# A change to a kernel

A Trainium2 kernel in raw Bass. Each change is traced through the code before it is run; then its result is given, and at the end why.

## The inputs

From the reference program:

~~~python
kernel_name = 'mk_adj_preln_d1_adj_r2_369c6d'
~~~

The reference program's inputs, by name, type and shape:

~~~text
x: float32 [64, 128, 128]
adj: float32 [64, 128, 128]
L0_gnn_w_se: float32 [3, 128]
L0_gnn_b_se: float32 [3]
L0_gnn_conv1_w: float32 [128, 128, 1]
L0_gnn_bn1_g: float32 [128]
L0_gnn_bn1_b: float32 [128]
L0_gnn_bn1_m: float32 [128]
L0_gnn_bn1_v: float32 [128]
L0_gnn_conv2_w: float32 [128, 128, 17]
L0_gnn_bn2_g: float32 [128]
L0_gnn_bn2_b: float32 [128]
L0_gnn_bn2_m: float32 [128]
L0_gnn_bn2_v: float32 [128]
L0_gnn_w_msg: float32 [128, 128]
L0_gnn_b_msg: float32 [128]
L0_gnn_w_ih: float32 [384, 256]
L0_gnn_b_ih: float32 [384]
L0_gnn_w_hh: float32 [384, 128]
L0_gnn_b_hh: float32 [384]
~~~

## The kernel

This version passes the check below. Parts that the changes do not touch are left out, as marked.

~~~python
from contextlib import ExitStack
import concourse.bass as bass
from concourse import mybir
F32 = mybir.dt.float32
F32R = mybir.dt.float32r
ALU = mybir.AluOpType
ACT = mybir.ActivationFunctionType
P = 128
NB = 64
GB = 8
CB = 4
NCH = GB // CB
NG = NB // GB
CW = CB * P
GW = GB * P
TAPS = 17
EPS = 1e-5
CPAD, UPAD, VPAD = P + 8, P // 2 + 4, P // 4 + 4
HALF, QUART = P // 2, P // 4
ORDER = "bac"
LEN1 = {"a": (TAPS + 1) // 2, "b": (TAPS + 1) // 2, "c": TAPS // 2}
def sub_taps():
    at, out = 0, []
# ... lines 24 to 29 left out
SUBS, NT = sub_taps()
CONV1, MSG = NT, NT + 1
def IH(gate, part):
    return NT + 2 + 2 * gate + part
def HH(gate):
    return NT + 8 + gate
SE = NT + 11
NBLK = NT + 12
R, Z, N = 0, 1, 2
Z_BANK = (6, 2)
S_ROWS = (0, 32, 64)
SK = 67
(G1, B1, M1, V1, G2, B2, M2, V2, BIR, BIZ, BIN, BHR, BHZ, BHN,
 SC1, SC2, C1B, C2B, HR, HZ, HN, T1, T2) = range(23)
def gnn_kernel(nc, x, adj, w_se, b_se, conv1_w, bn1_g, bn1_b, bn1_m, bn1_v, conv2_w, bn2_g, bn2_b,
               bn2_m, bn2_v, w_msg, b_msg, w_ih, b_ih, w_hh, b_hh, out):
    ctx = ExitStack()
    with ctx:
        def sb(name, shape, dt=F32):
            return ctx.enter_context(nc.sbuf_tensor(name, shape, dt))
        def sem(name):
            return ctx.enter_context(nc.semaphore(name))
        ident = sb("ident", [P, P])
        par = sb("par", [P, 24])
        se_b = sb("se_b", [SK, 1])
        wt_hi = sb("wt_hi", [P, NBLK, P], F32R)
        wt_lo = sb("wt_lo", [P, NBLK, P], F32R)
        bm_raw = sb("bm_raw", [33, P])
        bm_hi = sb("bm_hi", [33, P], F32R)
        bm = sb("bm", [33, CB, P], F32R)
        ones = sb("ones", [33, P], F32R)
        xin = sb("xin", [P, NCH, CB, P])
        xres = sb("xres", [P, NCH, CB, P])
        outb = sb("outb", [P, NCH, CB, P])
# ... lines 64 to 67 left out
        neg_half = sb("neg_half", [P, GB])
# ... lines 69 to 73 left out
        cp = sb("cp", [P, GB, CPAD])
# ... lines 75 to 77 left out
        v_hi = sb("v_hi", [P, 9, GB, VPAD], F32R)
        v_lo = sb("v_lo", [P, 9, GB, VPAD], F32R)
# ... lines 80 to 85 left out
        left = sb("left", [SK, GB, P])
        right = sb("right", [SK, GB, P])
        msg = sb("msg", [P, GB, P])
        aff_t = sb("aff_t", [P, GB, P])
        wt_msg = sb("wt_msg", [P, P])
# ... lines 91 to 94 left out
        def cut(width, which):
            a = spans[which]
            spans[which] += width
            assert spans[which] <= 9216
            return scratch[:, a:a + width]
        w2 = cut(P * TAPS, 0).rearrange("p (c k) -> p c k", k=TAPS)
        f1 = {u: cut(LEN1[u] * P, 0).rearrange("p (k c) -> p k c", c=P) for u in ORDER}
        fs = {u: cut((LEN1[u] + 1) // 2 * P, 0).rearrange("p (k c) -> p k c", c=P) for u in ORDER}
        w1_raw, msg_raw, se_raw = cut(P, 0), cut(P, 0), cut(P, 0)
        ih_raw = cut(6 * P, 0).rearrange("p (g k c) -> p g k c", g=3, k=2)
        hh_raw = cut(3 * P, 0).rearrange("p (g c) -> p g c", g=3)
# ... lines 106 to 112 left out
        gz = [cut(CW, 1) for _ in range(NCH)]
        gw = [cut(CW, 1) for _ in range(NCH)]
        bank = [ctx.enter_context(nc.psum_tensor(f"bank{i}", [P, CW], F32)) for i in range(8)]
        w_landed, c2_landed, par_landed = sem("w_landed"), sem("c2_landed"), sem("par_landed")
        x_landed = [sem(f"x_landed{c}") for c in range(NCH)]
        xres_landed = [sem(f"xres_landed{c}") for c in range(NCH)]
        mask_landed = sem("mask_landed")
        out_stored = [sem(f"out_stored{c}") for c in range(NCH)]
        pool_set, pool_par, ident_ready = sem("pool_set"), sem("pool_par"), sem("ident_ready")
        dve_set, dve_w, wt_ps, wt_hi_ready, wt_lo_ready = (
            sem("dve_set"), sem("dve_w"), sem("wt_ps"), sem("wt_hi_ready"), sem("wt_lo_ready"))
        stats_ready, mv_ready, rstd_ready, vpe_ready, hn_ready = (
            sem("stats_ready"), sem("mv_ready"), sem("rstd_ready"), sem("vpe_ready"), sem("hn_ready"))
        ht_ps, h_used, hf_ready, h_hi_ready, h_lo_ready, hf2_ready = (
            sem("ht_ps"), sem("h_used"), sem("hf_ready"), sem("h_hi_ready"), sem("h_lo_ready"), sem("hf2_ready"))
        conv1_ps, c_ready, u_ready, t_ready, v_hi_ready, v_lob_ready, v_loac_ready = (
            sem("conv1_ps"), sem("c_ready"), sem("u_ready"), sem("t_ready"), sem("v_hi_ready"),
            sem("v_lob_ready"), sem("v_loac_ready"))
# ... lines 131 to 133 left out
        s_ps, s_ready, sq_ready, dist_ps, e_ready, a_ready = (
            sem("s_ps"), sem("s_ready"), sem("sq_ready"), sem("dist_ps"),
            sem("e_ready"), sem("a_ready"))
        at_ps, at_ready, msg_ps, msg_ready = sem("at_ps"), sem("at_ready"), sem("msg_ps"), sem("msg_ready")
        nmp_ps, n_hi_ready, n_lo_ready = sem("nmp_ps"), sem("n_hi_ready"), sem("n_lo_ready")
        ghn_ps, r_ps, gin_ps, z_ps, ghn_ready, r_ready, z_ready = (
            sem("ghn_ps"), sem("r_ps"), sem("gin_ps"), sem("z_ps"), sem("ghn_ready"), sem("r_ready"),
# ... lines 141 to 144 left out
        x_v = x.rearrange("(k b) n d -> k n b d", b=CB)
        out_v = out.rearrange("(k b) n d -> k n b d", b=CB)
        adj_v = adj.rearrange("(g b) n m -> g n b m", b=GB)
        blocks = []
        for u in ORDER:
            n = LEN1[u]
            for v in ORDER:
                if v == "b":
                    blocks += [fs[u][:, i, :] for i in range((n + 1) // 2)]
                elif v == "a":
                    blocks += [f1[u][:, 2 * i, :] for i in range((n + 1) // 2)]
                else:
                    blocks += [f1[u][:, 2 * i + 1, :] for i in range(n // 2)]
        blocks += [w1_raw, msg_raw] + [ih_raw[:, g, k, :] for g in range(3) for k in range(2)]
        blocks += [hh_raw[:, g, :] for g in range(3)] + [se_raw]
        assert len(blocks) == NBLK
        lots = [list(range(i, min(i + CB, NBLK))) for i in range(NT, NBLK, CB)]
        lots += [list(range(i, min(i + CB, NT))) for i in range(0, NT, CB)]
        plain = -(-(NBLK - NT) // CB)
        def vec(a):
            return a.rearrange("(p a) -> p a", a=1)
        def v_src(q):
            u, v = ORDER[q // 3], ORDER[q % 3]
            if v != "b":
                return vt[:, 2 * (q // 3) + (v == "c"), :, :]
            return u_view(u, -1, 1 + QUART, 1)
# ... lines 171 to 178 left out
        def _(sp):
            def load_x(g, c):
                sp.dma_start(xin[:, c], x_v[NCH * g + c]).then_inc(x_landed[c], 16)
            def load_mask(g):
                sp.dma_start(mask, adj_v[g]).then_inc(mask_landed, 16)
            for c in range(NCH):
                load_x(0, c)
            sp.dma_start(w2, conv2_w).then_inc(c2_landed, 16)
            for i, p in enumerate((bn1_g, bn1_b, bn1_m, bn1_v, bn2_g, bn2_b, bn2_m, bn2_v)):
                sp.dma_start(par[:, i:i + 1], vec(p)).then_inc(par_landed, 16)
            for i in range(3):
                sp.dma_start(par[:, BIR + i:BIR + i + 1], vec(b_ih[i * P:(i + 1) * P])).then_inc(par_landed, 16)
                sp.dma_start(par[:, BHR + i:BHR + i + 1], vec(b_hh[i * P:(i + 1) * P])).then_inc(par_landed, 16)
            sp.wait_ge(pool_set, 3)
            for r in S_ROWS:
                sp.dma_start(se_raw[r:r + 3, :], w_se).then_inc(w_landed, 16)
                sp.dma_start(se_b[r:r + 3, :], vec(b_se)).then_inc(w_landed, 16)
            for r in (0, 32):
                sp.dma_start(bm_raw[r:r + 1, :], b_msg.rearrange("(a d) -> a d", a=1)).then_inc(w_landed, 16)
            sp.wait_ge(wt_lo_ready, len(lots))
            load_mask(0)
            sp.wait_ge(hn_ready, NCH)
            for c in range(NCH):
                load_x(1, c)
            def body(g, ahead, ahead2):
                for c in range(NCH):
                    previous(sp, out_ready, NCH * g)
                    sp.dma_start(xres[:, c], x_v[NCH * g + c]).then_inc(xres_landed[c], 16)
                if ahead:
                    sp.wait_ge(a_ready, NCH * g + NCH)
                    load_mask(g + 1)
                if ahead2:
                    sp.wait_ge(hn_ready, NCH * g + 2 * NCH)
                    for c in range(NCH):
                        load_x(g + 2, c)
                for c in range(NCH):
                    sp.wait_ge(out_ready, NCH * g + c + 1)
                    sp.dma_start(out_v[NCH * g + c], outb[:, c]).then_inc(out_stored[c], 16)
            body(0, True, True)
            with sp.Fori(1, NG - 2) as g:
                body(g, True, True)
            body(NG - 2, True, False)
            body(NG - 1, False, False)
            for c in range(NCH):
                sp.wait_ge(out_stored[c], 16 * NG)
        @block.gpsimd
        def _(pool):
            pool.memset(se_raw, 0.0).then_inc(pool_set, 1)
            pool.memset(se_b[:], 0.0).then_inc(pool_set, 1)
            pool.memset(bm_raw[:], 0.0).then_inc(pool_set, 1)
            pool.memset(ident[:], 0.0).then_inc(pool_set, 1)
            pool.memset(neg_half[:], -0.5).then_inc(pool_set, 1)
            pool.wait_ge(pool_set, 5)
            pool.affine_select(out=ident[:], in_=ident[:], compare_op=ALU.not_equal, fill=1.0, base=0,
                               pattern=[[-1, P]], channel_multiplier=1).then_inc(ident_ready, 1)
            def ln_scale(n):
                pool.wait_ge(vpe_ready, n)
                pool.tensor_tensor(rstd[:], vpe[:], neg_half[:], ALU.pow).then_inc(rstd_ready, 1)
            ln_scale(1)
            pool.wait_ge(par_landed, 14 * 16)
            for n, (g_, b_, m_, v_, sc, cb, t) in enumerate(((G1, B1, M1, V1, SC1, C1B, T1),
                                                             (G2, B2, M2, V2, SC2, C2B, T2))):
                col = lambda i: par[:, i:i + 1]
                pool.tensor_scalar(col(t), col(v_), EPS, None, ALU.add).then_inc(pool_par, 1)
                pool.wait_ge(pool_par, 5 * n + 1)
                pool.tensor_tensor(col(sc), col(t), neg_half[:, 0:1], ALU.pow).then_inc(pool_par, 1)
                pool.wait_ge(pool_par, 5 * n + 2)
                pool.tensor_tensor(col(sc), col(sc), col(g_), ALU.mult).then_inc(pool_par, 1)
                pool.wait_ge(pool_par, 5 * n + 3)
                pool.tensor_tensor(col(cb), col(m_), col(sc), ALU.mult).then_inc(pool_par, 1)
                pool.wait_ge(pool_par, 5 * n + 4)
                pool.tensor_tensor(col(cb), col(b_), col(cb), ALU.subtract).then_inc(pool_par, 1)
            def level1(g):
                pool.wait_ge(c_ready, NCH * g + NCH)
                previous(pool, t_ready, 6 * g)
                previous(pool, v_hi_ready, 9 * g)
# ... lines 255 to 263 left out
            def body(g, ahead):
                level1(g)
                for q in range(3, 6):
                    v_low(g, q)
                for c in range(NCH):
                    cs = slice(c * CB, (c + 1) * CB)
                    pool.wait_ge(e_ready, NCH * g + c + 1)
                    if c == 0:
                        pool.wait_ge(mask_landed, 16 * g + 16)
                    pool.tensor_tensor(aff[:, cs, :], aff[:, cs, :], mask[:, cs, :],
                                       ALU.mult).then_inc(a_ready, 1)
                for q in range(6, 9):
                    v_low(g, q)
                if ahead:
                    ln_scale(g + 2)
                pool.wait_ge(m_ready, 6 * g + 2)
                hv = hf[:].rearrange("p (b j t) -> p b j t", j=HALF, t=2)
                previous(pool, y_ready, 2 * g)
                pool.tensor_tensor(pa, hv[:, :, :, 0], mb[:], ALU.add).then_inc(p_ready, 1)
                pool.tensor_tensor(pc, hv[:, :, :, 1], mb[:], ALU.add).then_inc(p_ready, 1)
                for c in range(NCH):
                    pool.wait_ge(cand_ready, NCH * g + c + 1)
                    previous(pool, ot_ps, NCH * g)
                    pool.tensor_tensor(gw[c], hf2[:, c * CW:(c + 1) * CW], gn[c],
                                       ALU.subtract).then_inc(diff_ready, 1)
# ... lines 289 to 291 left out
            body(NG - 1, False)
        @block.scalar
        def _(act):
            act.dma_start(w1_raw, conv1_w.rearrange("o c k -> o (c k)")).then_inc(w_landed, 16)
            act.dma_start(msg_raw, w_msg).then_inc(w_landed, 16)
            act.dma_start(ih_raw, w_ih.rearrange("(g p) (k c) -> p g k c", g=3, k=2)).then_inc(w_landed, 16)
            act.dma_start(hh_raw, w_hh.rearrange("(g p) c -> p g c", g=3)).then_inc(w_landed, 16)
            def h_rows(g, c, first=False):
                cs = slice(c * CW, (c + 1) * CW)
                act.wait_ge(ht_ps, NCH * g + c + 1)
                if not first:
                    previous(act, hf2_ready, g)
                    previous(act, p_ready, 2 * g)
                    act.wait_ge(msg_ps, NCH * g)
                    act.wait_ge(h_used, NCH * (g - 1) + c + 1)
                act.activation(hf[:, cs], bank[c][:], ACT.Relu).then_inc(hf_ready, 1)
                act.activation(h_hi[:, cs], bank[c][:], ACT.Relu).then_inc(h_hi_ready, 1)
            for n, lot in enumerate(lots):
                if n == plain:
                    for c in range(NCH):
                        h_rows(0, c, first=True)
                act.wait_ge(wt_ps, n + 1)
                w = len(lot)
                if MSG in lot:
                    a = (MSG - lot[0]) * P
                    act.activation(wt_msg[:], bank[2 + n % 6][:, a:a + P], ACT.Copy)
                act.activation(wt_hi[:, lot[0]:lot[0] + w, :], bank[2 + n % 6][:, 0:w * P],
                               ACT.Copy).then_inc(wt_hi_ready, 1)
            act.wait_ge(dve_set, 15)
            act.wait_ge(pool_par, 10)
            act.wait_ge(w_landed, 12 * 16)
            def v_high(g, q):
                u, v = ORDER[q // 3], ORDER[q % 3]
                if v != "b":
                    act.wait_ge(t_ready, 6 * g + 2 * (q // 3) + (v == "c") + 1)
                elif u != "b":
                    act.wait_ge(u_ready, 2 * g + "ac".index(u) + 1)
                else:
                    act.wait_ge(c_ready, NCH * g + NCH)
                previous(act, conv2_ps, 9 * g)
                act.activation(v_hi[:, q, :, 1:QUART + 2], v_src(q), ACT.Copy).then_inc(v_hi_ready, 1)
# ... lines 333 to 351 left out
            def head(g):
                for c in range(NCH):
                    act.wait_ge(conv1_ps, NCH * g + c + 1)
                    previous(act, u_ready, 2 * g)
                    previous(act, v_lob_ready, 3 * g)
                    act.activation(cp[:, c * CB:(c + 1) * CB, 4:4 + P],
                                   bank[c][:].rearrange("p (b n) -> p b n", n=P), ACT.Relu,
                                   bias=par[:, C1B:C1B + 1]).then_inc(c_ready, 1)
                v_high(g, 0)
                squares(g, 0)
                v_high(g, 1)
                v_high(g, 2)
                squares(g, 1)
            def body(g, ahead):
                v_high(g, 3)
                for c in range(NCH):
                    act.wait_ge(msg_ps, NCH * g + c + 1)
                    act.activation(msg[:, c * CB:(c + 1) * CB, :], bank[Z_BANK[c]][:], ACT.Relu).then_inc(msg_ready, 1)
                m_shared(g, 0)
                v_high(g, 4)
                v_high(g, 5)
                previous(act, diff_ready, NCH * g)
                act.activation(hf2[:], hf[:], ACT.Copy).then_inc(hf2_ready, 1)
                for c in range(NCH):
                    act.wait_ge(dist_ps, NCH * g + c + 1)
# ... lines 377 to 390 left out
                for c in range(NCH):
# ... lines 392 to 400 left out
                    act.wait_ge(v_ready, NCH * g + c + 1)
                    act.activation(gn[c], gn[c], ACT.Tanh, bias=par[:, BIN:BIN + 1]).then_inc(cand_ready, 1)
                    act.wait_ge(z_ps, NCH * g + c + 1)
                    act.activation(gz[c], bank[Z_BANK[c]][:], ACT.Tanh, bias=par[:, HZ:HZ + 1],
                                   scale=0.5).then_inc(z_ready, 1)
                if ahead:
                    head(g + 1)
            head(0)
            body(0, True)
            with act.Fori(1, NG - 1) as g:
                body(g, True)
            body(NG - 1, False)
        @block.vector
        def _(dve):
            def ln_stats(g):
                for c in range(NCH):
                    dve.wait_ge(x_landed[c], 16 * g + 16)
                    for b in range(CB):
                        last = dve.bn_stats(stats[:, c * CB + b, :], xin[:, c, b, :])
                last.then_inc(stats_ready, 1)
# ... lines 421 to 427 left out
            def ln_rows(g):
                dve.wait_ge(rstd_ready, g + 1)
                previous(dve, ht_ps, NCH * g)
                for b in range(GB):
# ... lines 432 to 434 left out
                    if i == CB - 1:
                        last.then_inc(hn_ready, 1)
            def h_low(g, c):
                cs = slice(c * CW, (c + 1) * CW)
                dve.wait_ge(h_hi_ready, NCH * g + c + 1)
                dve.tensor_tensor(h_lo[:, cs], hf[:, cs], h_hi[:, cs], ALU.subtract).then_inc(h_lo_ready, 1)
            dve.memset(cp[:], 0.0).then_inc(dve_set, 1)
            dve.memset(left[:], 0.0).then_inc(dve_set, 1)
            dve.memset(right[:], 0.0).then_inc(dve_set, 1)
            dve.memset(v_hi[:].bitcast(F32), 0.0).then_inc(dve_set, 1)
            dve.memset(v_lo[:].bitcast(F32), 0.0).then_inc(dve_set, 1)
            dve.memset(bm[:].bitcast(F32), 0.0).then_inc(dve_set, 1)
            dve.memset(ones[:].bitcast(F32), 1.0).then_inc(dve_set, 1)
            dve.wait_ge(dve_set, 7)
            dve.memset(left[32:35], -0.5).then_inc(dve_set, 1)
            dve.memset(right[64:67], -0.5).then_inc(dve_set, 1)
            ln_stats(0)
            dve.wait_ge(stats_ready, 1)
            ln_moments(0)
            ln_rows(0)
            dve.wait_ge(w_landed, 12 * 16)
            dve.tensor_copy(bm_hi[:], bm_raw[:]).then_inc(dve_set, 1)
            dve.wait_ge(dve_set, 10)
            for b in range(CB):
                dve.tensor_copy(bm[0:1, b, :], bm_raw[0:1, :])
                last = dve.tensor_tensor(bm[32:33, b, :], bm_raw[32:33, :], bm_hi[32:33, :], ALU.subtract)
            last.then_inc(dve_set, 1)
            dve.wait_ge(par_landed, 14 * 16)
            dve.tensor_tensor(par[:, HR:HR + 2], par[:, BIR:BIR + 2], par[:, BHR:BHR + 2],
                              ALU.add).then_inc(dve_set, 1)
            dve.tensor_scalar(par[:, HN:HN + 1], par[:, BHN:BHN + 1], 0.5, None, ALU.mult).then_inc(dve_set, 1)
            dve.wait_ge(dve_set, 13)
            dve.tensor_scalar(par[:, HR:HR + 2], par[:, HR:HR + 2], 0.5, None, ALU.mult).then_inc(dve_set, 1)
            dve.wait_ge(pool_par, 3)
            dve.tensor_scalar(w1_raw, w1_raw, par[:, SC1:SC1 + 1], None, ALU.mult).then_inc(dve_set, 1)
            dve.wait_ge(pool_par, 10)
            dve.wait_ge(c2_landed, 16)
            w2k = w2.rearrange("p c k -> p k c")
            dve.tensor_scalar(f1["a"], w2k[:, 0:TAPS:2, :], par[:, SC2:SC2 + 1], None, ALU.mult).then_inc(dve_w, 1)
            dve.tensor_scalar(f1["c"], w2k[:, 1:TAPS:2, :], par[:, SC2:SC2 + 1], None, ALU.mult).then_inc(dve_w, 1)
            dve.wait_ge(dve_w, 2)
            n = LEN1["c"]
            dve.tensor_tensor(f1["b"][:, 0:n, :], f1["a"][:, 0:n, :], f1["c"], ALU.add).then_inc(dve_w, 1)
            dve.tensor_copy(f1["b"][:, n:n + 1, :], f1["a"][:, n:n + 1, :]).then_inc(dve_w, 1)
            dve.wait_ge(dve_w, 4)
            for u in ORDER:
                n = LEN1[u]
                h = n // 2
                last = dve.tensor_tensor(fs[u][:, 0:h, :], f1[u][:, 0:2 * h:2, :], f1[u][:, 1:2 * h:2, :], ALU.add)
                if n % 2:
                    last = dve.tensor_copy(fs[u][:, h:h + 1, :], f1[u][:, n - 1:n, :])
            last.then_inc(dve_w, 1)
            for n, lot in enumerate(lots):
                if n == plain:
                    for c in range(NCH):
                        h_low(0, c)
                dve.wait_ge(wt_hi_ready, n + 1)
                w = len(lot)
                bs = slice(lot[0], lot[0] + w)
                dve.tensor_tensor(wt_lo[:, bs, :], bank[2 + n % 6][:, 0:w * P].rearrange("p (b c) -> p b c", c=P),
                                  wt_hi[:, bs, :], ALU.subtract).then_inc(wt_lo_ready, 1)
            def level2(g, u):
                name = ORDER[u]
                if name == "b":
                    dve.wait_ge(c_ready, NCH * g + NCH)
                else:
                    dve.wait_ge(u_ready, 2 * g + "ac".index(name) + 1)
                previous(dve, v_hi_ready, 9 * g)
                previous(dve, v_loac_ready, 6 * g)
                n = QUART + 1
                odd = u_view(name, -1, n, 1)
                dve.tensor_tensor(vt[:, 2 * u], u_view(name, -1, n, 0), odd, ALU.subtract).then_inc(t_ready, 1)
                dve.tensor_tensor(vt[:, 2 * u + 1], u_view(name, 0, n, 0), odd, ALU.subtract).then_inc(t_ready, 1)
# ... lines 508 to 532 left out
            def head(g):
                level2(g, 0)
                v_low(g, 0)
                side_rows(g, 0)
                v_low(g, 1)
                v_low(g, 2)
                side_rows(g, 1)
            def body(g, ahead):
                def n_low(c):
                    cs = slice(c * CW, (c + 1) * CW)
                    dve.wait_ge(n_hi_ready, NCH * g + c + 1)
                    dve.tensor_tensor(n_lo[:, cs], bank[6 + c][:], n_hi[:, cs], ALU.subtract).then_inc(n_lo_ready, 1)
                level2(g, 1)
                level2(g, 2)
                if ahead:
                    ln_stats(g + 1)
                    dve.wait_ge(stats_ready, g + 2)
# ... lines 550 to 595 left out
                if ahead:
                    head(g + 1)
                residual(1)
            head(0)
            body(0, True)
            with dve.Fori(1, NG - 1) as g:
                body(g, True)
            body(NG - 1, False)
        @block.tensor
        def _(pe):
            def three(dst, blk, hi, lo, start, stop):
                pe.matmul(dst, wt_hi[:, blk, :], hi, start=start, stop=False)
                pe.matmul(dst, wt_hi[:, blk, :], lo, start=False, stop=False)
                return pe.matmul(dst, wt_lo[:, blk, :], hi, start=False, stop=stop)
            def h_transpose(g, c):
                pe.wait_ge(hn_ready, NCH * g + c + 1)
                previous(pe, mbs_ready, 3 * g) if c == 0 else previous(pe, m_ready, 6 * g)
                for b in range(CB):
                    last = pe.transpose(bank[c][:, b * P:(b + 1) * P], hn[:, c, b, :], ident[:])
                last.then_inc(ht_ps, 1)
            pe.wait_ge(ident_ready, 1)
            pe.wait_ge(w_landed, 12 * 16)
            for n, lot in enumerate(lots):
                if n == 0:
                    pe.wait_ge(dve_set, 15)
                if n == plain:
                    for c in range(NCH):
                        h_transpose(0, c)
                    pe.wait_ge(dve_w, 5)
                if n >= 6:
                    previous(pe, wt_lo_ready, n - 5)
                for i, blk in enumerate(lot):
                    last = pe.transpose(bank[2 + n % 6][:, i * P:(i + 1) * P], blocks[blk], ident[:])
                last.then_inc(wt_ps, 1)
            pe.wait_ge(wt_lo_ready, len(lots))
            def sub_conv(g, q):
                at, n = SUBS[q]
                u, v = q // 3, q % 3
                if u == 0:
                    pe.wait_ge(v_lob_ready, 3 * g + q + 1)
                    if v == 2:
                        pe.wait_ge(msg_ready, NCH * g + NCH)
                else:
                    pe.wait_ge(v_loac_ready, 6 * g + q - 2)
                    if v == 0:
# ... lines 641 to 694 left out
            def head(g):
                for c in range(NCH):
                    cs = slice(c * CW, (c + 1) * CW)
                    pe.wait_ge(h_lo_ready, NCH * g + c + 1)
                    three(bank[c][:], CONV1, h_hi[:, cs], h_lo[:, cs], True, True).then_inc(conv1_ps, 1)
                for c in range(NCH):
                    cs = slice(c * CW, (c + 1) * CW)
                    previous(pe, r_ready, NCH * g) if c == 0 else previous(pe, v_ready, NCH * g)
                    dst = bank[4 + c][0:96, :]
                    pe.matmul(dst, wt_hi[:, SE, 0:96], h_hi[:, cs], start=True, stop=False)
                    pe.matmul(dst, wt_hi[:, SE, 0:96], h_lo[:, cs], start=False, stop=False)
                    pe.matmul(dst, wt_lo[:, SE, 0:96], h_hi[:, cs], start=False, stop=True).then_inc(s_ps, 1)
                for c in range(NCH):
                    previous(pe, z_ready, NCH * (g - 1) + c + 1)
                    pe.matmul(bank[Z_BANK[c]][:], ones[:], bm[:], start=True, stop=False)
                    for b in range(CB):
                        hs = slice((c * CB + b) * P, (c * CB + b + 1) * P)
                        last = pe.matmul(bank[Z_BANK[c]][:, b * P:(b + 1) * P], hf[:, hs], wt_msg[:],
                                         start=False, stop=(b == CB - 1))
                    last.then_inc(msg_ps, 1)
            def distance(g, c):
                pe.wait_ge(s_ready, 2 * (NCH * g + c + 1))
# ... lines 717 to 721 left out
            def body(g, ahead):
                for q in range(9):
                    sub_conv(g, q)
                    if q == 1:
                        distance(g, 0)
                        distance(g, 1)
                    if q in (4, 5):
                        a_transpose(g, q - 4)
                    if q in (6, 7):
                        gather(g, q - 6)
                gates(g, 0, ahead)
                gates(g, 1, ahead)
                out_transpose(g, 0)
                if ahead:
                    head(g + 1)
                out_transpose(g, 1)
            head(0)
            body(0, True)
            with pe.Fori(1, NG - 1) as g:
                body(g, True)
            body(NG - 1, False)
def previous(engine, semaphore, count):
    if not isinstance(count, int) or count > 0:
        engine.wait_ge(semaphore, count)
_INS = ["x", "adj", "w_se", "b_se", "conv1_w", "bn1_g", "bn1_b", "bn1_m", "bn1_v", "conv2_w", "bn2_g", "bn2_b",
        "bn2_m", "bn2_v", "w_msg", "b_msg", "w_ih", "b_ih", "w_hh", "b_hh"]
def kernel(**inputs):
# ... lines 749 to 753 left out
    for name in _INS:
        a = np.ascontiguousarray(inputs[name if name in ("x", "adj") else "L0_gnn_" + name])
        arrays[f"in_{name}"] = a
        args.append(nc.dram_tensor(f"in_{name}", a.shape, mybir.dt.from_np(a.dtype), kind="ExternalInput").ap())
    out = nc.dram_tensor("out", (NB, P, P), F32, kind="ExternalOutput").ap()
# ... lines 759 to 761 left out
~~~

## The check

Each version is built for the chip and then run in the instruction-level simulator with its race detector on. The run must end, and the outputs must be finite and agree with the reference within bounds. A version can fail by a data race, a semaphore race, a deadlock, NaN or inf, wrong values, a read of memory that it has not written, or a refusal by the build. The simulator fills memory that was never written with NaN and refuses most reads of bytes that still belong to an earlier tile.

## Change 1, to the kernel above

~~~diff
--- before.py
+++ after.py
@@ -39,8 +39,8 @@
 Z_BANK = (6, 2)
 S_ROWS = (0, 32, 64)
 SK = 67
-(G1, B1, M1, V1, G2, B2, M2, V2, BIR, BIZ, BIN, BHR, BHZ, BHN,
- SC1, SC2, C1B, C2B, HR, HZ, HN, T1, T2) = range(23)
+(G1, G2, B1, B2, M1, M2, V1, V2, BIR, BIZ, BIN, BHR, BHZ, BHN,
+ SC1, SC2, C1B, C2B, HR, HZ, HN, T1) = range(22)
 def gnn_kernel(nc, x, adj, w_se, b_se, conv1_w, bn1_g, bn1_b, bn1_m, bn1_v, conv2_w, bn2_g, bn2_b,
                bn2_m, bn2_v, w_msg, b_msg, w_ih, b_ih, w_hh, b_hh, out):
     ctx = ExitStack()
@@ -54,10 +54,7 @@
         se_b = sb("se_b", [SK, 1])
         wt_hi = sb("wt_hi", [P, NBLK, P], F32R)
         wt_lo = sb("wt_lo", [P, NBLK, P], F32R)
-        bm_raw = sb("bm_raw", [33, P])
-        bm_hi = sb("bm_hi", [33, P], F32R)
-        bm = sb("bm", [33, CB, P], F32R)
-        ones = sb("ones", [33, P], F32R)
+        bm = sb("bm", [P, P])
         xin = sb("xin", [P, NCH, CB, P])
         xres = sb("xres", [P, NCH, CB, P])
         outb = sb("outb", [P, NCH, CB, P])
@@ -99,7 +96,7 @@
             return scratch[:, a:a + width]
         w2 = cut(P * TAPS, 0).rearrange("p (c k) -> p c k", k=TAPS)
         f1 = {u: cut(LEN1[u] * P, 0).rearrange("p (k c) -> p k c", c=P) for u in ORDER}
-        fs = {u: cut((LEN1[u] + 1) // 2 * P, 0).rearrange("p (k c) -> p k c", c=P) for u in ORDER}
+        fs = {u: cut(LEN1[u] // 2 * P, 0).rearrange("p (k c) -> p k c", c=P) for u in ORDER}
         w1_raw, msg_raw, se_raw = cut(P, 0), cut(P, 0), cut(P, 0)
         ih_raw = cut(6 * P, 0).rearrange("p (g k c) -> p g k c", g=3, k=2)
         hh_raw = cut(3 * P, 0).rearrange("p (g c) -> p g c", g=3)
@@ -113,14 +110,18 @@
         gz = [cut(CW, 1) for _ in range(NCH)]
         gw = [cut(CW, 1) for _ in range(NCH)]
         bank = [ctx.enter_context(nc.psum_tensor(f"bank{i}", [P, CW], F32)) for i in range(8)]
-        w_landed, c2_landed, par_landed = sem("w_landed"), sem("c2_landed"), sem("par_landed")
+        w1_landed, w_landed, se_landed, c2_landed = (
+            sem("w1_landed"), sem("w_landed"), sem("se_landed"), sem("c2_landed"))
+        bn_landed, gb_landed, bm_landed = sem("bn_landed"), sem("gb_landed"), sem("bm_landed")
         x_landed = [sem(f"x_landed{c}") for c in range(NCH)]
         xres_landed = [sem(f"xres_landed{c}") for c in range(NCH)]
         mask_landed = sem("mask_landed")
         out_stored = [sem(f"out_stored{c}") for c in range(NCH)]
         pool_set, pool_par, ident_ready = sem("pool_set"), sem("pool_par"), sem("ident_ready")
-        dve_set, dve_w, wt_ps, wt_hi_ready, wt_lo_ready = (
-            sem("dve_set"), sem("dve_w"), sem("wt_ps"), sem("wt_hi_ready"), sem("wt_lo_ready"))
+        pads_set, bias_set, w1_scaled, f1_ac, f1_b, fs_b, fs_ac = (
+            sem("pads_set"), sem("bias_set"), sem("w1_scaled"), sem("f1_ac"), sem("f1_b"), sem("fs_b"),
+            sem("fs_ac"))
+        wt_ps, wt_hi_ready, wt_lo_ready = sem("wt_ps"), sem("wt_hi_ready"), sem("wt_lo_ready")
         stats_ready, mv_ready, rstd_ready, vpe_ready, hn_ready = (
             sem("stats_ready"), sem("mv_ready"), sem("rstd_ready"), sem("vpe_ready"), sem("hn_ready"))
         ht_ps, h_used, hf_ready, h_hi_ready, h_lo_ready, hf2_ready = (
@@ -134,7 +135,8 @@
         s_ps, s_ready, sq_ready, dist_ps, e_ready, a_ready = (
             sem("s_ps"), sem("s_ready"), sem("sq_ready"), sem("dist_ps"),
             sem("e_ready"), sem("a_ready"))
-        at_ps, at_ready, msg_ps, msg_ready = sem("at_ps"), sem("at_ready"), sem("msg_ps"), sem("msg_ready")
+        at_ps, at_ready, msg_ps, msg_sum_ready, msg_ready = (
+            sem("at_ps"), sem("at_ready"), sem("msg_ps"), sem("msg_sum_ready"), sem("msg_ready"))
         nmp_ps, n_hi_ready, n_lo_ready = sem("nmp_ps"), sem("n_hi_ready"), sem("n_lo_ready")
         ghn_ps, r_ps, gin_ps, z_ps, ghn_ready, r_ready, z_ready = (
             sem("ghn_ps"), sem("r_ps"), sem("gin_ps"), sem("z_ps"), sem("ghn_ready"), sem("r_ready"),
@@ -145,22 +147,24 @@
         x_v = x.rearrange("(k b) n d -> k n b d", b=CB)
         out_v = out.rearrange("(k b) n d -> k n b d", b=CB)
         adj_v = adj.rearrange("(g b) n m -> g n b m", b=GB)
-        blocks = []
-        for u in ORDER:
-            n = LEN1[u]
-            for v in ORDER:
-                if v == "b":
-                    blocks += [fs[u][:, i, :] for i in range((n + 1) // 2)]
-                elif v == "a":
-                    blocks += [f1[u][:, 2 * i, :] for i in range((n + 1) // 2)]
-                else:
-                    blocks += [f1[u][:, 2 * i + 1, :] for i in range(n // 2)]
+        def tap1(u, k):
+            return f1["a" if u == "b" and k >= LEN1["c"] else u][:, k, :]
+        def tap2(u, v, k):
+            if v == "b" and 2 * k + 1 < LEN1[u]:
+                return fs[u][:, k, :]
+            return tap1(u, 2 * k + (v == "c"))
+        blocks = [tap2(u, v, k) for q, (u, v) in enumerate((u, v) for u in ORDER for v in ORDER)
+                  for k in range(SUBS[q][1])]
         blocks += [w1_raw, msg_raw] + [ih_raw[:, g, k, :] for g in range(3) for k in range(2)]
         blocks += [hh_raw[:, g, :] for g in range(3)] + [se_raw]
         assert len(blocks) == NBLK
         lots = [list(range(i, min(i + CB, NBLK))) for i in range(NT, NBLK, CB)]
+        plain = len(lots)
+        assert plain == 3 and lots[0][0] == CONV1
+        lots[0], lots[1] = lots[1], lots[0]
         lots += [list(range(i, min(i + CB, NT))) for i in range(0, NT, CB)]
-        plain = -(-(NBLK - NT) // CB)
+        assert len(lots) == plain + 10
+        LOT_BANK = (2, 3, 4) + (7, 3, 0, 1) * 3
         def vec(a):
             return a.rearrange("(p a) -> p a", a=1)
         def v_src(q):
@@ -183,23 +187,22 @@
                 sp.dma_start(mask, adj_v[g]).then_inc(mask_landed, 16)
             for c in range(NCH):
                 load_x(0, c)
+            sp.dma_start(w1_raw, conv1_w.rearrange("o c k -> o (c k)")).then_inc(w1_landed, 16)
+            sp.dma_start(ih_raw, w_ih.rearrange("(g p) (k c) -> p g k c", g=3, k=2)).then_inc(w_landed, 16)
             sp.dma_start(w2, conv2_w).then_inc(c2_landed, 16)
-            for i, p in enumerate((bn1_g, bn1_b, bn1_m, bn1_v, bn2_g, bn2_b, bn2_m, bn2_v)):
-                sp.dma_start(par[:, i:i + 1], vec(p)).then_inc(par_landed, 16)
-            for i in range(3):
-                sp.dma_start(par[:, BIR + i:BIR + i + 1], vec(b_ih[i * P:(i + 1) * P])).then_inc(par_landed, 16)
-                sp.dma_start(par[:, BHR + i:BHR + i + 1], vec(b_hh[i * P:(i + 1) * P])).then_inc(par_landed, 16)
-            sp.wait_ge(pool_set, 3)
+            sp.dma_start(hh_raw, w_hh.rearrange("(g p) c -> p g c", g=3)).then_inc(w_landed, 16)
+            sp.dma_start(msg_raw, w_msg).then_inc(w_landed, 16)
+            sp.wait_ge(pool_set, 2)
             for r in S_ROWS:
-                sp.dma_start(se_raw[r:r + 3, :], w_se).then_inc(w_landed, 16)
-                sp.dma_start(se_b[r:r + 3, :], vec(b_se)).then_inc(w_landed, 16)
-            for r in (0, 32):
-                sp.dma_start(bm_raw[r:r + 1, :], b_msg.rearrange("(a d) -> a d", a=1)).then_inc(w_landed, 16)
-            sp.wait_ge(wt_lo_ready, len(lots))
-            load_mask(0)
+                sp.dma_start(se_raw[r:r + 3, :], w_se).then_inc(se_landed, 16)
+            for r in S_ROWS:
+                sp.dma_start(se_b[r:r + 3, :], vec(b_se)).then_inc(se_landed, 16)
+            sp.dma_start(bm[:], b_msg.partition_broadcast(P)).then_inc(bm_landed, 16)
             sp.wait_ge(hn_ready, NCH)
             for c in range(NCH):
                 load_x(1, c)
+            sp.wait_ge(f1_ac, 2)
+            load_mask(0)
             def body(g, ahead, ahead2):
                 for c in range(NCH):
                     previous(sp, out_ready, NCH * g)
@@ -225,29 +228,34 @@
         def _(pool):
             pool.memset(se_raw, 0.0).then_inc(pool_set, 1)
             pool.memset(se_b[:], 0.0).then_inc(pool_set, 1)
-            pool.memset(bm_raw[:], 0.0).then_inc(pool_set, 1)
             pool.memset(ident[:], 0.0).then_inc(pool_set, 1)
             pool.memset(neg_half[:], -0.5).then_inc(pool_set, 1)
+            pool.memset(right[:], 0.0).then_inc(pool_set, 1)
             pool.wait_ge(pool_set, 5)
             pool.affine_select(out=ident[:], in_=ident[:], compare_op=ALU.not_equal, fill=1.0, base=0,
                                pattern=[[-1, P]], channel_multiplier=1).then_inc(ident_ready, 1)
+            pool.memset(right[64:67], -0.5).then_inc(pool_set, 1)
             def ln_scale(n):
                 pool.wait_ge(vpe_ready, n)
                 pool.tensor_tensor(rstd[:], vpe[:], neg_half[:], ALU.pow).then_inc(rstd_ready, 1)
+            def cols(i):
+                return par[:, i:i + 2]
+            pool.wait_ge(bn_landed, 8 * 16)
+            pool.tensor_scalar(cols(V1), cols(V1), EPS, None, ALU.add).then_inc(pool_par, 1)
+            pool.wait_ge(pool_par, 1)
+            pool.tensor_tensor(cols(SC1), cols(V1), neg_half[:, 0:2], ALU.pow).then_inc(pool_par, 1)
+            pool.wait_ge(pool_par, 2)
+            pool.tensor_tensor(cols(SC1), cols(SC1), cols(G1), ALU.mult).then_inc(pool_par, 1)
             ln_scale(1)
-            pool.wait_ge(par_landed, 14 * 16)
-            for n, (g_, b_, m_, v_, sc, cb, t) in enumerate(((G1, B1, M1, V1, SC1, C1B, T1),
-                                                             (G2, B2, M2, V2, SC2, C2B, T2))):
-                col = lambda i: par[:, i:i + 1]
-                pool.tensor_scalar(col(t), col(v_), EPS, None, ALU.add).then_inc(pool_par, 1)
-                pool.wait_ge(pool_par, 5 * n + 1)
-                pool.tensor_tensor(col(sc), col(t), neg_half[:, 0:1], ALU.pow).then_inc(pool_par, 1)
-                pool.wait_ge(pool_par, 5 * n + 2)
-                pool.tensor_tensor(col(sc), col(sc), col(g_), ALU.mult).then_inc(pool_par, 1)
-                pool.wait_ge(pool_par, 5 * n + 3)
-                pool.tensor_tensor(col(cb), col(m_), col(sc), ALU.mult).then_inc(pool_par, 1)
-                pool.wait_ge(pool_par, 5 * n + 4)
-                pool.tensor_tensor(col(cb), col(b_), col(cb), ALU.subtract).then_inc(pool_par, 1)
+            pool.wait_ge(pool_par, 3)
+            pool.tensor_tensor(cols(C1B), cols(M1), cols(SC1), ALU.mult).then_inc(pool_par, 1)
+            pool.wait_ge(pool_par, 4)
+            pool.tensor_tensor(cols(C1B), cols(B1), cols(C1B), ALU.subtract).then_inc(pool_par, 1)
+            pool.wait_ge(f1_ac, 2)
+            for u in "ac":
+                h = LEN1[u] // 2
+                pool.tensor_tensor(fs[u], f1[u][:, 0:2 * h:2, :], f1[u][:, 1:2 * h:2, :],
+                                   ALU.add).then_inc(fs_ac, 1)
             def level1(g):
                 pool.wait_ge(c_ready, NCH * g + NCH)
                 previous(pool, t_ready, 6 * g)
@@ -292,10 +300,12 @@
             body(NG - 1, False)
         @block.scalar
         def _(act):
-            act.dma_start(w1_raw, conv1_w.rearrange("o c k -> o (c k)")).then_inc(w_landed, 16)
-            act.dma_start(msg_raw, w_msg).then_inc(w_landed, 16)
-            act.dma_start(ih_raw, w_ih.rearrange("(g p) (k c) -> p g k c", g=3, k=2)).then_inc(w_landed, 16)
-            act.dma_start(hh_raw, w_hh.rearrange("(g p) c -> p g c", g=3)).then_inc(w_landed, 16)
+            for i, p in ((V1, bn1_v), (V2, bn2_v), (G1, bn1_g), (G2, bn2_g), (M1, bn1_m), (M2, bn2_m),
+                         (B1, bn1_b), (B2, bn2_b)):
+                act.dma_start(par[:, i:i + 1], vec(p)).then_inc(bn_landed, 16)
+            for i in range(3):
+                act.dma_start(par[:, BIR + i:BIR + i + 1], vec(b_ih[i * P:(i + 1) * P])).then_inc(gb_landed, 16)
+                act.dma_start(par[:, BHR + i:BHR + i + 1], vec(b_hh[i * P:(i + 1) * P])).then_inc(gb_landed, 16)
             def h_rows(g, c, first=False):
                 cs = slice(c * CW, (c + 1) * CW)
                 act.wait_ge(ht_ps, NCH * g + c + 1)
@@ -306,20 +316,14 @@
                     act.wait_ge(h_used, NCH * (g - 1) + c + 1)
                 act.activation(hf[:, cs], bank[c][:], ACT.Relu).then_inc(hf_ready, 1)
                 act.activation(h_hi[:, cs], bank[c][:], ACT.Relu).then_inc(h_hi_ready, 1)
-            for n, lot in enumerate(lots):
-                if n == plain:
-                    for c in range(NCH):
-                        h_rows(0, c, first=True)
+            def lot_high(n):
+                lot = lots[n]
                 act.wait_ge(wt_ps, n + 1)
-                w = len(lot)
+                w, src = len(lot), bank[LOT_BANK[n]]
                 if MSG in lot:
                     a = (MSG - lot[0]) * P
-                    act.activation(wt_msg[:], bank[2 + n % 6][:, a:a + P], ACT.Copy)
-                act.activation(wt_hi[:, lot[0]:lot[0] + w, :], bank[2 + n % 6][:, 0:w * P],
-                               ACT.Copy).then_inc(wt_hi_ready, 1)
-            act.wait_ge(dve_set, 15)
-            act.wait_ge(pool_par, 10)
-            act.wait_ge(w_landed, 12 * 16)
+                    act.activation(wt_msg[:], src[:, a:a + P], ACT.Copy)
+                act.activation(wt_hi[:, lot[0]:lot[0] + w, :], src[:, 0:w * P], ACT.Copy).then_inc(wt_hi_ready, 1)
             def v_high(g, q):
                 u, v = ORDER[q // 3], ORDER[q % 3]
                 if v != "b":
@@ -365,8 +369,9 @@
             def body(g, ahead):
                 v_high(g, 3)
                 for c in range(NCH):
-                    act.wait_ge(msg_ps, NCH * g + c + 1)
-                    act.activation(msg[:, c * CB:(c + 1) * CB, :], bank[Z_BANK[c]][:], ACT.Relu).then_inc(msg_ready, 1)
+                    act.wait_ge(msg_sum_ready, NCH * g + c + 1)
+                    m = msg[:, c * CB:(c + 1) * CB, :]
+                    act.activation(m, m, ACT.Relu).then_inc(msg_ready, 1)
                 m_shared(g, 0)
                 v_high(g, 4)
                 v_high(g, 5)
@@ -405,7 +410,23 @@
                                    scale=0.5).then_inc(z_ready, 1)
                 if ahead:
                     head(g + 1)
+            act.wait_ge(pool_par, 3)
+            act.wait_ge(c2_landed, 16)
+            w2k = w2.rearrange("p c k -> p k c")
+            for i, u in enumerate("ac"):
+                act.activation(f1[u], w2k[:, i:TAPS:2, :], ACT.Copy, scale=par[:, SC2:SC2 + 1]).then_inc(f1_ac, 1)
+            for n in range(plain):
+                lot_high(n)
+            for c in range(NCH):
+                h_rows(0, c, first=True)
+            act.wait_ge(pads_set, 8)
+            act.wait_ge(bias_set, 3)
+            act.wait_ge(pool_set, 6)
+            act.wait_ge(pool_par, 5)
+            act.wait_ge(se_landed, 6 * 16)
             head(0)
+            for n in range(plain, len(lots)):
+                lot_high(n)
             body(0, True)
             with act.Fori(1, NG - 1) as g:
                 body(g, True)
@@ -438,60 +459,33 @@
                 cs = slice(c * CW, (c + 1) * CW)
                 dve.wait_ge(h_hi_ready, NCH * g + c + 1)
                 dve.tensor_tensor(h_lo[:, cs], hf[:, cs], h_hi[:, cs], ALU.subtract).then_inc(h_lo_ready, 1)
-            dve.memset(cp[:], 0.0).then_inc(dve_set, 1)
-            dve.memset(left[:], 0.0).then_inc(dve_set, 1)
-            dve.memset(right[:], 0.0).then_inc(dve_set, 1)
-            dve.memset(v_hi[:].bitcast(F32), 0.0).then_inc(dve_set, 1)
-            dve.memset(v_lo[:].bitcast(F32), 0.0).then_inc(dve_set, 1)
-            dve.memset(bm[:].bitcast(F32), 0.0).then_inc(dve_set, 1)
-            dve.memset(ones[:].bitcast(F32), 1.0).then_inc(dve_set, 1)
-            dve.wait_ge(dve_set, 7)
-            dve.memset(left[32:35], -0.5).then_inc(dve_set, 1)
-            dve.memset(right[64:67], -0.5).then_inc(dve_set, 1)
+            dve.memset(cp[:, :, 0:4], 0.0).then_inc(pads_set, 1)
+            dve.memset(cp[:, :, 4 + P:CPAD], 0.0).then_inc(pads_set, 1)
+            for v in (v_hi, v_lo):
+                dve.memset(v[:, :, :, 0:1].bitcast(F32), 0.0).then_inc(pads_set, 1)
+                dve.memset(v[:, :, :, QUART + 2:VPAD].bitcast(F32), 0.0).then_inc(pads_set, 1)
+            dve.memset(left[:], 0.0).then_inc(pads_set, 1)
+            dve.wait_ge(pads_set, 7)
+            dve.memset(left[32:35], -0.5).then_inc(pads_set, 1)
             ln_stats(0)
             dve.wait_ge(stats_ready, 1)
             ln_moments(0)
+            dve.wait_ge(pool_par, 3)
+            dve.wait_ge(w1_landed, 16)
+            dve.tensor_scalar(w1_raw, w1_raw, par[:, SC1:SC1 + 1], None, ALU.mult).then_inc(w1_scaled, 1)
             ln_rows(0)
-            dve.wait_ge(w_landed, 12 * 16)
-            dve.tensor_copy(bm_hi[:], bm_raw[:]).then_inc(dve_set, 1)
-            dve.wait_ge(dve_set, 10)
-            for b in range(CB):
-                dve.tensor_copy(bm[0:1, b, :], bm_raw[0:1, :])
-                last = dve.tensor_tensor(bm[32:33, b, :], bm_raw[32:33, :], bm_hi[32:33, :], ALU.subtract)
-            last.then_inc(dve_set, 1)
-            dve.wait_ge(par_landed, 14 * 16)
+            dve.wait_ge(gb_landed, 6 * 16)
             dve.tensor_tensor(par[:, HR:HR + 2], par[:, BIR:BIR + 2], par[:, BHR:BHR + 2],
-                              ALU.add).then_inc(dve_set, 1)
-            dve.tensor_scalar(par[:, HN:HN + 1], par[:, BHN:BHN + 1], 0.5, None, ALU.mult).then_inc(dve_set, 1)
-            dve.wait_ge(dve_set, 13)
-            dve.tensor_scalar(par[:, HR:HR + 2], par[:, HR:HR + 2], 0.5, None, ALU.mult).then_inc(dve_set, 1)
-            dve.wait_ge(pool_par, 3)
-            dve.tensor_scalar(w1_raw, w1_raw, par[:, SC1:SC1 + 1], None, ALU.mult).then_inc(dve_set, 1)
-            dve.wait_ge(pool_par, 10)
-            dve.wait_ge(c2_landed, 16)
-            w2k = w2.rearrange("p c k -> p k c")
-            dve.tensor_scalar(f1["a"], w2k[:, 0:TAPS:2, :], par[:, SC2:SC2 + 1], None, ALU.mult).then_inc(dve_w, 1)
-            dve.tensor_scalar(f1["c"], w2k[:, 1:TAPS:2, :], par[:, SC2:SC2 + 1], None, ALU.mult).then_inc(dve_w, 1)
-            dve.wait_ge(dve_w, 2)
-            n = LEN1["c"]
-            dve.tensor_tensor(f1["b"][:, 0:n, :], f1["a"][:, 0:n, :], f1["c"], ALU.add).then_inc(dve_w, 1)
-            dve.tensor_copy(f1["b"][:, n:n + 1, :], f1["a"][:, n:n + 1, :]).then_inc(dve_w, 1)
-            dve.wait_ge(dve_w, 4)
-            for u in ORDER:
-                n = LEN1[u]
-                h = n // 2
-                last = dve.tensor_tensor(fs[u][:, 0:h, :], f1[u][:, 0:2 * h:2, :], f1[u][:, 1:2 * h:2, :], ALU.add)
-                if n % 2:
-                    last = dve.tensor_copy(fs[u][:, h:h + 1, :], f1[u][:, n - 1:n, :])
-            last.then_inc(dve_w, 1)
-            for n, lot in enumerate(lots):
-                if n == plain:
-                    for c in range(NCH):
-                        h_low(0, c)
+                              ALU.add).then_inc(bias_set, 1)
+            dve.tensor_scalar(par[:, HN:HN + 1], par[:, BHN:BHN + 1], 0.5, None, ALU.mult).then_inc(bias_set, 1)
+            dve.wait_ge(bias_set, 2)
+            dve.tensor_scalar(par[:, HR:HR + 2], par[:, HR:HR + 2], 0.5, None, ALU.mult).then_inc(bias_set, 1)
+            def lot_low(n):
+                lot = lots[n]
                 dve.wait_ge(wt_hi_ready, n + 1)
                 w = len(lot)
                 bs = slice(lot[0], lot[0] + w)
-                dve.tensor_tensor(wt_lo[:, bs, :], bank[2 + n % 6][:, 0:w * P].rearrange("p (b c) -> p b c", c=P),
+                dve.tensor_tensor(wt_lo[:, bs, :], bank[LOT_BANK[n]][:, 0:w * P].rearrange("p (b c) -> p b c", c=P),
                                   wt_hi[:, bs, :], ALU.subtract).then_inc(wt_lo_ready, 1)
             def level2(g, u):
                 name = ORDER[u]
@@ -543,6 +537,11 @@
                     dve.wait_ge(n_hi_ready, NCH * g + c + 1)
                     dve.tensor_tensor(n_lo[:, cs], bank[6 + c][:], n_hi[:, cs], ALU.subtract).then_inc(n_lo_ready, 1)
                 level2(g, 1)
+                for c in range(NCH):
+                    dve.wait_ge(msg_ps, NCH * g + c + 1)
+                    dve.tensor_tensor(msg[:, c * CB:(c + 1) * CB, :],
+                                      bank[Z_BANK[c]][:].rearrange("p (b d) -> p b d", d=P),
+                                      bm[:].unsqueeze(1).broadcast_to([P, CB, P]), ALU.add).then_inc(msg_sum_ready, 1)
                 level2(g, 2)
                 if ahead:
                     ln_stats(g + 1)
@@ -596,7 +595,21 @@
                 if ahead:
                     head(g + 1)
                 residual(1)
+            for n in range(plain):
+                lot_low(n)
+            for c in range(NCH):
+                h_low(0, c)
+            dve.wait_ge(f1_ac, 2)
+            n = LEN1["c"]
+            dve.tensor_tensor(f1["b"][:, 0:n, :], f1["a"][:, 0:n, :], f1["c"], ALU.add).then_inc(f1_b, 1)
+            dve.wait_ge(f1_b, 1)
+            dve.tensor_tensor(fs["b"], f1["b"][:, 0:n:2, :], f1["b"][:, 1:n:2, :], ALU.add).then_inc(fs_b, 1)
+            dve.wait_ge(se_landed, 6 * 16)
+            dve.wait_ge(bm_landed, 16)
+            dve.wait_ge(pads_set, 8)
             head(0)
+            for n in range(plain, len(lots)):
+                lot_low(n)
             body(0, True)
             with dve.Fori(1, NG - 1) as g:
                 body(g, True)
@@ -613,28 +626,23 @@
                 for b in range(CB):
                     last = pe.transpose(bank[c][:, b * P:(b + 1) * P], hn[:, c, b, :], ident[:])
                 last.then_inc(ht_ps, 1)
-            pe.wait_ge(ident_ready, 1)
-            pe.wait_ge(w_landed, 12 * 16)
-            for n, lot in enumerate(lots):
-                if n == 0:
-                    pe.wait_ge(dve_set, 15)
-                if n == plain:
-                    for c in range(NCH):
-                        h_transpose(0, c)
-                    pe.wait_ge(dve_w, 5)
-                if n >= 6:
-                    previous(pe, wt_lo_ready, n - 5)
-                for i, blk in enumerate(lot):
-                    last = pe.transpose(bank[2 + n % 6][:, i * P:(i + 1) * P], blocks[blk], ident[:])
+            def lot_transpose(n):
+                if n > plain:
+                    before = [m for m in range(n) if LOT_BANK[m] == LOT_BANK[n]]
+                    if before:
+                        pe.wait_ge(wt_lo_ready, before[-1] + 1)
+                    else:
+                        pe.wait_ge(c_ready, NCH)
+                for i, blk in enumerate(lots[n]):
+                    last = pe.transpose(bank[LOT_BANK[n]][:, i * P:(i + 1) * P], blocks[blk], ident[:])
                 last.then_inc(wt_ps, 1)
-            pe.wait_ge(wt_lo_ready, len(lots))
             def sub_conv(g, q):
                 at, n = SUBS[q]
                 u, v = q // 3, q % 3
                 if u == 0:
                     pe.wait_ge(v_lob_ready, 3 * g + q + 1)
                     if v == 2:
-                        pe.wait_ge(msg_ready, NCH * g + NCH)
+                        pe.wait_ge(msg_sum_ready, NCH * g + NCH)
                 else:
                     pe.wait_ge(v_loac_ready, 6 * g + q - 2)
                     if v == 0:
@@ -706,11 +714,10 @@
                     pe.matmul(dst, wt_lo[:, SE, 0:96], h_hi[:, cs], start=False, stop=True).then_inc(s_ps, 1)
                 for c in range(NCH):
                     previous(pe, z_ready, NCH * (g - 1) + c + 1)
-                    pe.matmul(bank[Z_BANK[c]][:], ones[:], bm[:], start=True, stop=False)
                     for b in range(CB):
                         hs = slice((c * CB + b) * P, (c * CB + b + 1) * P)
                         last = pe.matmul(bank[Z_BANK[c]][:, b * P:(b + 1) * P], hf[:, hs], wt_msg[:],
-                                         start=False, stop=(b == CB - 1))
+                                         start=True, stop=True)
                     last.then_inc(msg_ps, 1)
             def distance(g, c):
                 pe.wait_ge(s_ready, 2 * (NCH * g + c + 1))
@@ -735,7 +742,26 @@
                 if ahead:
                     head(g + 1)
                 out_transpose(g, 1)
+            pe.wait_ge(ident_ready, 1)
+            pe.wait_ge(w_landed, 3 * 16)
+            lot_transpose(0)
+            pe.wait_ge(w1_scaled, 1)
+            lot_transpose(1)
+            pe.wait_ge(se_landed, 6 * 16)
+            lot_transpose(2)
+            for c in range(NCH):
+                h_transpose(0, c)
+            pe.wait_ge(wt_lo_ready, plain)
             head(0)
+            for n in range(plain, len(lots)):
+                if n == plain:
+                    pe.wait_ge(fs_b, 1)
+                if n == plain + 3:
+                    pe.wait_ge(fs_ac, 2)
+                lot_transpose(n)
+            pe.wait_ge(wt_lo_ready, len(lots))
+            pe.wait_ge(pads_set, 8)
+            pe.wait_ge(pool_set, 6)
             body(0, True)
             with pe.Fori(1, NG - 1) as g:
                 body(g, True)
~~~

### Trace

1. The diff, hunk by hunk.
- `par` columns are paired (G 0-1, B 2-3, M 4-5, V 6-7, SC 14-15, C1B/C2B 16-17); `T2` goes.
- `bm` becomes [P,P]; `bm_raw`, `bm_hi`, `ones` go; each `fs[u]` has 4 blocks.
- `par_landed`, `dve_set`, `dve_w` are split into per-purpose semaphores; `msg_sum_ready` is added.
- `blocks` comes from `tap1`/`tap2`; lots 0 and 1 swap; `LOT_BANK` is new.
- SP loads the weights and a broadcast `bm`; `load_mask(0)` waits on `f1_ac`.
- Pool fills `right`, does the BN math two columns wide, builds `fs["a"]`, `fs["c"]`.
- ACT loads `par`, builds `f1["a"]`, `f1["c"]`, applies Relu to `msg` in place, runs `head(0)` before lots 3-12.
- DVE zeroes only the pads of `cp`, `v_hi` and `v_lo`, adds `bm` to the message bank, builds `f1["b"]`, `fs["b"]`.
- PE drops the bias matmul, uses four `start=True` matmuls, reorders the prologue.

2. Blocks. LEN1 is a=9, b=9, c=8, so the old counts are 5+5+4, 5+5+4, 4+4+4 = 40 = NT, giving 10 lots, as asserted; NBLK=52, plain=3. `sub_taps` is left out. For (b,b), k=0..3 reads `fs["b"]`; k=4 fails `9 < 9` and becomes `tap1("b", 8)`, which is `f1["a"][:, 8]`, the value the old copies placed there. (b,a) k=4 maps to the same block. Is the now unwritten `f1["b"][:, 8]` read? `f1["b"][:, 0:n:2]` and `1:n:2` with n=8 stop at 7, and `tap1` diverts k=8, so no. (c,b) k=3 has 7<8 and reads `fs["c"][3]`, in range.

3. Inputs of each lot. Lot 0 is blocks 44-47 (ih), lot 1 is 40-43 (w1, msg, ih, ih), lot 2 is 48-51 (hh, se). `w_landed` has three DMAs and the wait is the full 48; `w1_scaled` 1 precedes lot 1; `se_landed` has six DMAs and the wait of 96 precedes lot 2. Lots 3-5 hold blocks 0-11: `fs_b` 1 follows DVE's waits on `f1_ac` 2 and `f1_b` 1. The first `fs["a"]` block is 14, in lot 6 = `plain + 3`, where `pe.wait_ge(fs_ac, 2)` stands. Every DMA semaphore is waited at its full count.

4. Banks of the lots. `head(0)` writes 0, 1, 4, 5, 6, 2 after `wt_lo_ready` 3, so lots 0 (bank 2) and 2 (bank 4) are drained. Lot 3 takes bank 7, untouched so far, with no wait. Lot 4 takes bank 3 and waits `wt_lo_ready` 2 (lot 1). Lots 5 and 6 take banks 0 and 1, have no earlier lot and wait `c_ready` 2, ACT's two reads of conv1. Lot 7 waits 4 (lot 3), lot 12 takes bank 3 and waits 9 (lot 8). No late lot touches 2, 4, 5 or 6, which still hold message and s data. ACT and DVE reads of one bank are ordered by `wt_hi_ready`. `body(0)` starts at `wt_lo_ready` 13.

5. A cycle in the prologue? Pool's third `pool_par` needs only `bn_landed`, and comes before `ln_scale(1)`; DVE issues `ln_moments(0)` before waiting `pool_par` 3, so `rstd_ready` 1 arrives. ACT: `f1`, lots 0-2, `h_rows`; DVE: lots 0-2, `h_low`; PE: lots 0-2, `h_transpose`, `head(0)`. These orders agree. ACT's and DVE's `head(0)` need `conv1_ps` and the s banks, both issued by PE before lot 3. PE's lot 7 needs `lot_low(3)`, which follows DVE's `head(0)`; its printed waits do not depend on a late lot. `squares`, `side_rows`, `v_low` are partly left out.

6. `par`. V += EPS in place, SC = V^-0.5, SC *= G, C = M*SC, C = B - C, each behind `pool_par` 1..4; total 5. `neg_half[:, 0:2]` is set under `pool_set` 5. ACT reads SC2 after 3 and C1B after 5. `bias_set` totals 3, with the in-place HR scaling behind wait 2. DVE's removed `pool_par` 10 wait is covered through `c_ready`, raised by ACT after `pool_par` 5.

7. Fills. `pool_set`: `se_raw`, `se_b` are the first two, SP waits 2; five before the `affine_select`; `right[64:67]` makes 6, issued after wait 5. DVE has no `pool_set` wait: can it write `right` early? `level2(0, 0)` waits `c_ready` 2, and ACT passed `pool_set` 6 before that. `pads_set`: 2+4+1 = 7, then 8. `cp` pads 0:4 and 132:136 with ACT's 4:132 cover CPAD=136. `v_hi` pads 0:1 and 34:36 with `1:QUART + 2` cover VPAD=36. The range `v_low` writes into `v_lo` is left out.

8. Message path. Four `start=True` matmuls hit disjoint 128-column ranges of one bank. The Trainium skill, PSUM — Partial Sum Buffer, states that `first_mm` clears bits, not data, so earlier columns survive and nothing accumulates. DVE adds `bm` (behind `bm_landed` 16) with one PSUM input, which that page allows. g=0: `msg_ps` 1, 2 give `msg_sum_ready` 1, 2, then Relu gives `msg_ready` 1, 2; g=7 ends at 16 throughout. PE's q=2 wait on `msg_sum_ready` 2g+2 frees both banks. Deadlock? `level2(g, 1)` precedes the add and its printed waits are on `u_ready` and earlier-group counts, none behind the Relu.

9. Overwrite of `msg` in group g against `gather(g-1)`. `msg_ps` for g is raised by matmuls issued after that gather, and the Trainium skill, TensorE: Matmul & The Clock Gate, states that matmuls complete in program order. The removed `msg_ready` wait at q=2 raises whether `gather` sees the Relu result; its waits are left out. In the printed ACT order the Relus stand before `m_shared(g, 0)` and `v_high(g, 4)`, whose results PE's later sub-convolutions appear to need, but that link runs through unseen lines.

10. `mask`. The old wait on `wt_lo_ready` suggests that `mask` shares `scratch` with the weights. The new wait `f1_ac` 2 marks the end of the only reads of `w2`, columns 0-2175. `mask` is 1024 columns wide; it is safe if it lies within `w2`, and a race with lots if it reaches `f1` from column 2176. Its `cut` is left out. Other writers: ACT's `body(0)` follows `lot_high(12)`, behind `wt_ps` 13, when PE has read every block.

11. New operands. Copy with a `[128,1]` pointer scale is an operand form the ScalarE takes; the DMA source broadcast repeats the source only, with 128 partitions outermost; the strided memsets keep a 4-byte dtype. How the builder treats `unsqueeze(1).broadcast_to` the Trainium skill does not say. SBUF use shrinks, as does span 0.

12. Weighing. All printed counts, bank reuses and first reads close on a printed line, and no certain fault appears. The open points are the position of `mask`, the waits of `gather` and the builder's handling of the broadcast view, all unseen. The riskiest new access is `load_mask(0)` into shared scratch while lots 3-12 are pending, closed by `sp.wait_ge(f1_ac, 2)` for the `w2` range; next is lot 5 on bank 0, closed by `pe.wait_ge(c_ready, NCH)`. The version is expected to pass, with a data race the likeliest alternative.

Verdict before the run: it passes the check (chance of passing: 68 in 100).

### Result

The version failed with a data race.

~~~text
RaceCondition: Serialization hazard (Pool instruction with Q7 core 4 writing SBUF partitions 64-79 then Pool instruction with Q7 core 0 writing SBUF partitions 64-79): the earlier instruction is Pool instruction #11 and engine Pool is only synchronized with Pool instructions through #9 when the current instruction issues; two Q7 cores both reading, or both writing, the same 16 SBUF partitions at the same time can corrupt data and hang the Pool engine (seen on trn2 hardware). Make the Pool engine wait for the earlier instruction's completion before it issues the current one.
Earlier instruction:
I-167 :  PL TensorScalarAffineSelect out=[dt.float32@ident_set:[[128, 128], [1, 128]]] in=[R[Pool_val_1065353216_168], dt.float32@ident_set:[[128, 128], [1, 128]]] base=0 pattern=[[-1, 128]] channel_multiplier=1 compare_op=AluOpType.not_equal fill_value=nan  update:S[ident_ready]++1
Current instruction:
I-170 :  PL Memset out=[dt.float32@right_set+65536:[[1024, 3], [1, 1024]]] mode=Const constant=3204448256  update:S[pool_set]++1
~~~

## Trying a fix

The earlier instruction, Pool #11, is the `affine_select` over all of `ident`: core 4 serves partitions 64-79. The current one is the added `pool.memset(right[64:67], -0.5)`. Its operand starts at partition 64, so core 0 serves 64-79. Pool is synchronized with itself only through #9; `pool.wait_ge(pool_set, 5)` covers the fills, not the select, so both cores may write there at once, although the tensors differ. The line moved from DVE set it off. A repair needs Pool to wait on `ident_ready` 1 before the memset. The same slip follows it: `cols(V1)` covers 128 partitions from 0, so core 4 returns to 64-79 with only `bn_landed` waited. Waiting `pool_set` 6 there closes that side. Both waits keep the fill on Pool, as the change intended.

~~~diff
--- before.py
+++ after.py
@@ -235,5 +235,7 @@
             pool.affine_select(out=ident[:], in_=ident[:], compare_op=ALU.not_equal, fill=1.0, base=0,
                                pattern=[[-1, P]], channel_multiplier=1).then_inc(ident_ready, 1)
+            pool.wait_ge(ident_ready, 1)
             pool.memset(right[64:67], -0.5).then_inc(pool_set, 1)
+            pool.wait_ge(pool_set, 6)
             def ln_scale(n):
                 pool.wait_ge(vpe_ready, n)
~~~

The short memset is now fenced on both sides: the select has completed before it, and it has completed before the `cols(V1)` operation. Both waits name increments that Pool itself has already issued, and five fills plus this memset make 6, so no cycle or wrong count arises. The remaining risk is a fault that this early stop hid, most likely the place of `mask` in `scratch` or an unseen wait in `gather`. A pass is more likely than not. Chance of passing: 70 in 100.

The patched version passed the check.

The run confirms that the two waits together clear the reported pair and that no other fault showed; the patched version was not run on a chip. The patch is a cure: it adds real order and gives up only the overlap of the short memset with its two Pool neighbours. The second wait was not tested alone. The memset could instead return to DVE behind a wait on Pool's fill of `right`, at the cost of that part of the change.

## Why change 1 failed

The deciding rule comes from the message: two Q7 cores must not both write the same 16 partitions at once, here even in different tensors. The Trainium skill, GPSIMD Engine Reference, agrees that consecutive Pool instructions are no barrier between cores. Before the change this fill ran on DVE behind `dve.wait_ge(dve_set, 7)`, so no such Pool pair existed. On trn2 the overlap has been seen to corrupt data and hang the engine; whether the cores meet depends on timing.

The trace in hindsight. Step 7 went wrong: "`right[64:67]` makes 6, issued after wait 5." It ordered the memset only against the earlier fill `pool.memset(right[:], 0.0)` and against DVE's accesses, and did not look at its neighbours on the same engine, which work on other tensors. The print shows a Pool operand that starts at partition 64 between two 128-partition writes, with no completion wait on either side. Step 12's "no certain fault appears" followed from this gap. The counts of steps 3 and 4, on which the prologue rests, hold. The patched version keeps `sp.wait_ge(f1_ac, 2)` before `load_mask(0)`, the risk of step 10, and the simulator raised nothing there.

To carry over. When an instruction is moved onto Pool, compare the start partitions of its operands with those of the Pool instructions around it. Where the starts make two different cores both read, or both write, the same 16 partitions, Pool must wait for the earlier instruction's completion before it issues the later one, even when the tensors differ.
